# A change to a kernel

A Trainium2 kernel in Tile for eight cores. Each change is traced through the code before it is run; then its result is given, and at the end why.

## The inputs

From the reference program:

~~~python
kernel_name = 'mk_adj_resnorm_d1_adj_r2_423bc6'
~~~

The reference program's inputs, by name, type and shape, before any split over the cores:

~~~text
x: bfloat16 [16, 512, 384]
adj: bfloat16 [16, 512, 512]
L0_gnn_wq: bfloat16 [384, 384]
L0_gnn_bq: bfloat16 [384]
L0_gnn_wk: bfloat16 [384, 384]
L0_gnn_bk: bfloat16 [384]
L0_gnn_wv: bfloat16 [384, 384]
L0_gnn_bv: bfloat16 [384]
L0_gnn_wo: bfloat16 [384, 384]
L0_gnn_bo: bfloat16 [384]
L0_gnn_w1: bfloat16 [384, 1536]
L0_gnn_b1: bfloat16 [1536]
L0_gnn_w2: bfloat16 [1536, 384]
L0_gnn_b2: bfloat16 [384]
L0_gnn_alpha1: bfloat16 [384]
L0_gnn_gamma1: bfloat16 [384]
L0_gnn_alpha2: bfloat16 [384]
L0_gnn_gamma2: bfloat16 [384]
~~~

## The kernel

This version passes the check below.

~~~python
from contextlib import ExitStack
from concourse import bass, mybir
from concourse.libnrt import PhysicalAddress, get_dma_mask_from_physical, logical_to_physical_core_id
from concourse.masks import make_identity
AF = mybir.ActivationFunctionType
ALU = mybir.AluOpType
BF = mybir.dt.bfloat16
F32 = mybir.dt.float32
ET = mybir.EngineType
NB = 2
N = 512
D = 384
H = 8
DH = 48
F = 1536
KC = D // 128
FB = F // 128
TB = N // 128
EPS = 1e-6
LN_EPS = 1e-5
SCALE = DH ** -0.5
P = "L0_gnn_"
POOL_MULTS = ((0, 0, 1), (0, 0, 2), (0, 1, 0), (0, 1, 2), (0, 2, 0), (0, 2, 2), (0, 3, 0), (1, 0, 0), (1, 0, 2), (1, 1, 0), (1, 1, 2), (1, 2, 0), (1, 3, 0))
def input_shard_spec():
    c = ("core_a", "core_b", "hbm")
    return {"x": (c, None, None), "adj": (c, None, None)}
def _phys(logical, node):
    return logical_to_physical_core_id(logical, node, trn_type="TRN2")
class Kernel:
    def __init__(self, tc, ins, out):
        self.tc, self.nc, self.ins, self.out = tc, tc.nc, ins, out
    def mm(self, name):
        return self.ps.tile([128, 512], F32, name=name, tag="mm", bufs=3)
    def mmb(self, name):
        return self.ps.tile([128, 512], BF, name=name, tag="mm", bufs=3)
    def load_inputs(self):
        nc, ins, c = self.nc, self.ins, self.const
        self.x = [c.tile([128, TB, D], BF, name=f"x{b}") for b in range(NB)]
        self.adjTa = self.att.tile([128, NB, TB, N], BF, name="adjT")
        self.adjT = [self.adjTa[:, b] for b in range(NB)]
        self.xT = [c.tile([128, KC, N], BF, name=f"xT{b}") for b in range(NB)]
        self.ident = c.tile([128, 128], BF, name="ident")
        warm = c.tile([128, N], BF, name="warm")
        nc.vector.memset(warm[:], 0.0)
        self.warm = warm
        make_identity(nc, self.ident[:])
        q = nc.sync
        def lx(b):
            q.dma_start(out=self.x[b][:], in_=ins["x"][b].rearrange("(j p) d -> p j d", p=128))
        def la(b):
            q.dma_start_transpose(out=self.adjT[b], in_=ins["adj"][b])
        def lw(name, kc, n, pool=None, **kw):
            t = (c if pool is None else pool).tile([128, kc, n], BF, name=name, **kw)
            q.dma_start(out=t[:], in_=ins[P + name].rearrange("(c p) n -> p c n", p=128))
            return t
        for h in range(2):
            q.dma_start(out=self.x[0][:, 2 * h:2 * h + 2], in_=ins["x"][0, 256 * h:256 * h + 256].rearrange("(j p) d -> p j d", p=128))
        wq0 = lw("wq", KC, D, self.att)
        wk0 = lw("wk", KC, D, self.att)
        rows = [c.tile([32, 128], BF, name=f"rows{i}") for i in range(2)]
        self.rows = rows
        for t in rows:
            nc.vector.memset(t[:], 0.0)
        a = nc.scalar
        for i, nm in enumerate(("bq", "bk")):
            a.dma_start(
                out=rows[0][4 * i:4 * i + 4, :].rearrange("r (s e) -> r s e", s=2)[:, :, 0:DH],
                in_=ins[P + nm].rearrange("(r s e) -> r s e", s=2, e=DH),
            )
        for o, nm in ((0, "b1"), (12, "alpha1"), (15, "gamma1")):
            e = o + (FB if nm == "b1" else KC)
            a.dma_start(out=rows[1][o:e, :], in_=ins[P + nm].rearrange("(r e) -> r e", e=128))
        la(0)
        bc = {}
        for nm in ("bv", "bo", "gamma2", "b2", "alpha2", "alpha1", "gamma1"):
            bc[nm] = c.tile([128, D], BF, name=nm + "_bc")
        self.bc = bc
        def lbc(*nms):
            for nm in nms:
                q.dma_start(out=bc[nm][:], in_=ins[P + nm][:].partition_broadcast(128))
        self.wv = lw("wv", KC, D)
        lbc("bv")
        self.wo = lw("wo", KC, D)
        lbc("bo")
        q.dma_start_transpose(out=self.xT[1][:], in_=ins["x"][1])
        la(1)
        lx(1)
        lbc("gamma2", "alpha1", "gamma1", "b2", "alpha2")
        self.w1 = lw("w1", KC, F)
        self.w2 = lw("w2", FB, D)
        self.scratch = self.sm.tile([128, 1], F32, name="scratch")
        nc.scalar.activation(self.scratch[:], warm[:, 0:1], AF.Exp)
        wp = self.mm("warm_ps")
        for _ in range(5):
            nc.tensor.matmul(wp[:], lhsT=warm[:, 0:128], rhs=warm[:], start=True, stop=True)
        self.wq = c.tile([128, KC, H, 64], BF, name="wqp")
        self.wk = c.tile([128, KC, H, 64], BF, name="wkp")
        nc.vector.memset(self.wq[:, :, :, DH:64], 0.0)
        nc.vector.memset(self.wk[:, :, :, DH:64], 0.0)
        self.wraw = wq0, wk0
        self.cols = c.tile([128, 32], F32, name="cols")
        self.eps = c.tile([128, 3], F32, name="eps")
        nc.gpsimd.memset(self.eps[:, 2:3], -1.0)
        nc.gpsimd.memset(self.eps[:, 0:1], EPS)
        nc.gpsimd.memset(self.eps[:, 1:2], LN_EPS)
        self.nhalf = c.tile([128, TB], F32, name="nhalf")
        nc.vector.memset(self.nhalf[:], -0.5)
        self.ones = c.tile([128, 1], BF, name="ones")
        nc.vector.memset(self.ones[:], 1.0)
        self.chka = c.tile([128, NB, 34], F32, name="chk")
        self.chk = [self.chka[:, b] for b in range(NB)]
        self.amin = [c.tile([128, 2], F32, name=f"amin{b}") for b in range(NB)]
        self.x1T = [c.tile([128, KC, N], BF, name=f"x1T{b}") for b in range(NB)]
        self.hT = [c.tile([128, FB, N], BF, name=f"hT{b}") for b in range(NB)]
        self.ctxT = [c.tile([128, KC, N], BF, name=f"ctxT{b}") for b in range(NB)]
        self.g1b2 = c.tile([128, D], BF, name="g1b2")
        self.xr = [c.tile([128, TB, D], BF, name=f"xr{b}") for b in range(NB)]
        self.u = self.xr
        self.r = [c.tile([128, TB, D], BF, name=f"r{b}") for b in range(NB)]
        self.ctxa = c.tile([128, NB, TB, D], BF, name="ctx")
        self.ctx = [self.ctxa[:, b] for b in range(NB)]
        at = self.att
        self.qTa = at.tile([128, NB, H // 2, N], BF, name="qT")
        self.kTa = at.tile([128, NB, H // 2, N], BF, name="kT")
        self.qT = [self.qTa[:, b] for b in range(NB)]
        self.kT = [self.kTa[:, b] for b in range(NB)]
        self.expA = [at.tile([128, TB, N], BF, name=f"expA{b}") for b in range(NB)]
        self.vaa = at.tile([128, NB, TB, H, DH + 1], BF, name="va")
        self.va = [self.vaa[:, b] for b in range(NB)]
        for b in range(NB):
            nc.gpsimd.memset(self.va[b][:, :, :, DH:DH + 1], 1.0)
        self.Ps, self.es, self.f2, self.bok = {}, {}, {}, None
    def head(self):
        nc = self.nc
        ps = [self.mmb("xT_ps") for _ in range(KC)]
        for h in range(2):
            for i, p in enumerate(ps):
                for t in (2 * h, 2 * h + 1):
                    nc.tensor.transpose(p[:, t * 128:(t + 1) * 128], self.x[0][:, t, i * 128:(i + 1) * 128], self.ident[:])
        w = self.ps.tile([128, 2, 512], F32, name="s", tag="s", bufs=2)
        for _ in range(2):
            nc.tensor.matmul(w[:, 0], lhsT=self.warm[:, 0:128], rhs=self.warm[:], start=True, stop=True)
        for i, p in enumerate(ps):
            if i == 1:
                nc.scalar.copy(self.xT[0][:, i, :], p[:])
            else:
                nc.vector.tensor_copy(self.xT[0][:, i, :], p[:])
        self.pad(0, 0, 2)
        self.pad(0, 2, H)
        self.columns(0)
        self.pad(1, 0, 2)
        self.pad(1, 2, H)
    def pad(self, i, lo, hi):
        dst = (self.wq, self.wk)[i]
        src = self.wraw[i][:].rearrange("p c (h e) -> p c h e", e=DH)
        self.nc.vector.tensor_copy(dst[:, :, lo:hi, 0:DH], src[:, :, lo:hi, :])
    def columns(self, i):
        nc = self.nc
        pr = self.mmb("rows_ps")
        nc.tensor.transpose(pr[:, 0:32], self.rows[i][:], self.ident[0:32, 0:32])
        if i == 0:
            nc.vector.tensor_copy(self.cols[:, 0:8], pr[:, 0:8])
        else:
            nc.vector.tensor_copy(self.cols[:, 8:26], pr[:, 0:18])
    def consts_xr(self, b):
        for t in range(TB):
            self.nc.gpsimd.tensor_add(self.xr[b][:, t], self.x[b][:, t], self.bc["bo"][:])
    def consts_g1b2(self):
        self.nc.gpsimd.tensor_add(self.g1b2[:], self.bc["gamma1"][:], self.bc["b2"][:])
    def resid(self, b, t):
        nc = self.nc
        nc.vector.tensor_mul(self.u[b][:, t], self.r[b][:, t], self.bc["alpha1"][:])
        nc.vector.tensor_add(self.u[b][:, t], self.u[b][:, t], self.g1b2[:])
    def consts_xg(self, b):
        for t in range(TB):
            self.nc.gpsimd.tensor_add(self.x[b][:, t], self.x[b][:, t], self.bc["gamma2"][:])
    def qk(self, b, hp, which=(0, 1)):
        nc = self.nc
        for i in which:
            w, dst, col = ((self.wq, self.qT[b], 0), (self.wk, self.kT[b], 4))[i]
            p = self.mm("qk_ps")
            for c in range(KC):
                nc.tensor.matmul(p[:], lhsT=w[:, c, 2 * hp:2 * hp + 2, :].rearrange("p h e -> p (h e)"), rhs=self.xT[b][:, c, :], start=c == 0, stop=c == KC - 1)
            bias = self.cols[:, col + hp:col + hp + 1]
            if col and (b, hp) not in ((0, 1), (0, 2), (0, 3), (1, 0), (1, 1), (1, 2), (1, 3)):
                nc.scalar.activation(dst[:, hp, :], p[:], AF.Identity, bias=bias)
            else:
                nc.vector.tensor_scalar(out=dst[:, hp, :], in0=p[:], scalar1=bias, scalar2=1.0 if col else SCALE, op0=ALU.add, op1=ALU.mult)
    def expa(self, b, half):
        r = slice(2 * half, 2 * half + 2)
        self.nc.scalar.activation(self.expA[b][:, r, :], self.adjT[b][:, r, :], AF.Exp, accum_out=self.chk[b][:, 32 + half:33 + half])
    def v(self, b, t):
        nc = self.nc
        p = self.mm("v_ps")
        for c in range(KC):
            nc.tensor.matmul(p[:, 0:D], lhsT=self.xT[b][:, c, t * 128:(t + 1) * 128], rhs=self.wv[:, c, :], start=c == 0, stop=c == KC - 1)
        nc.vector.tensor_add(self.va[b][:, t, :, 0:DH], p[:, 0:D].rearrange("p (h e) -> p h e", e=DH), self.bc["bv"][:].rearrange("p (h e) -> p h e", e=DH))
    def score(self, b, hp, kb):
        nc = self.nc
        s = self.ps.tile([128, 2, 512], F32, name="s", tag="s", bufs=2)
        for hh in range(2):
            r = slice(64 * hh, 64 * hh + DH)
            nc.tensor.matmul(s[:, hh, :], lhsT=self.kT[b][r, hp, kb * 128:(kb + 1) * 128], rhs=self.qT[b][r, hp, :], start=True, stop=True)
        e = self.att.tile([128, 2, N], BF, name="e", bufs=8)
        nc.scalar.activation(e[:], s[:], AF.Exp)
        self.es[b, hp, kb] = e
    def mult(self, b, hp, kb):
        nc = self.nc
        pt = self.att.tile([128, 2, N], BF, name="pt", bufs=10)
        eng = nc.gpsimd if (b, hp, kb) in POOL_MULTS else nc.vector
        eng.tensor_mul(pt[:], self.es[b, hp, kb][:], self.expA[b][:, kb:kb + 1, :].to_broadcast([128, 2, N]))
        self.Ps[b, hp, kb] = pt
    def pv(self, b, hp, hh):
        nc = self.nc
        if hh == 0:
            self.pvt = self.ps.tile([128, 2, TB, DH + 1], F32, name="pv", tag="pv", bufs=1)
        pv = self.pvt
        if True:
            for t in range(TB):
                for i, kb in enumerate((1, 2, 0, 3)):
                    nc.tensor.matmul(pv[:, hh, t, :], lhsT=self.Ps[b, hp, kb][:, hh, t * 128:(t + 1) * 128], rhs=self.va[b][:, kb, 2 * hp + hh, :], start=i == 0, stop=i == TB - 1)
    def pv_rz(self, b, hp):
        self.rz = self.chk[b][:, 8 * hp:8 * hp + 8].rearrange("p (s t) -> p s t", s=2)
        self.nc.vector.reciprocal(self.rz, self.pvt[:, :, :, DH])
    def pv_norm(self, b, hp):
        nc, pv = self.nc, self.pvt
        nc.vector.tensor_mul(
            self.ctx[b][:, :, 2 * hp * DH:(2 * hp + 2) * DH].rearrange("p t (s e) -> p t s e", s=2),
            pv[:, :, :, 0:DH].rearrange("p s t e -> p t s e"),
            self.rz.rearrange("p s t -> p t s").unsqueeze(3).to_broadcast([128, TB, 2, DH]),
        )
    def pv_fin(self, b, hp):
        self.pv_rz(b, hp)
        self.pv_norm(b, hp)
    def adj_min(self, b, h):
        src = self.adjT[b][:, 2 * h:2 * h + 2].rearrange("p j k -> p (j k)")
        m = self.hT[1][:, 2 * h:2 * h + 2].rearrange("p j k -> p (j k)")
        self.nc.vector.tensor_scalar(out=m, in0=src, scalar1=-100.0, scalar2=100.0, op0=ALU.max, op1=ALU.min, accum_out=self.amin[b][:, h:h + 1])
    def bias_ok(self, b, h):
        nc, a = self.nc, self.amin[b][:, h:h + 1]
        o = self.const.tile([128, 1], F32, name=f"bok{b}{h}")
        if self.bok is None:
            nc.vector.tensor_scalar(out=o[:], in0=a, scalar1=-32.0, scalar2=None, op0=ALU.is_ge)
        else:
            nc.vector.scalar_tensor_tensor(out=o[:], in0=a, scalar=-32.0, in1=self.bok[:], op0=ALU.is_ge, op1=ALU.mult)
        self.bok = o
    def range_check(self):
        nc, sm = self.nc, self.sm
        hi = sm.tile([128, 1], F32, name="rzhi")
        lo = sm.tile([128, 1], F32, name="rzlo")
        t = sm.tile([128, 1], F32, name="rt")
        self.okm = self.const.tile([128, 1], BF, name="okm")
        rz = self.chka[:].rearrange("p b n -> p (b n)")
        nc.vector.tensor_reduce(out=hi[:], in_=rz, axis=mybir.AxisListType.X, op=ALU.max)
        nc.vector.tensor_reduce(out=lo[:], in_=rz, axis=mybir.AxisListType.X, op=ALU.min)
        self.bias_ok(1, 1)
        nc.vector.scalar_tensor_tensor(out=t[:], in0=hi[:], scalar=1e13, in1=self.bok[:], op0=ALU.is_le, op1=ALU.mult)
        nc.vector.scalar_tensor_tensor(out=self.okm[:], in0=lo[:], scalar=1e-30, in1=t[:], op0=ALU.is_ge, op1=ALU.mult)
    def safe_flag(self):
        nc = self.nc
        cnt = self.const.tile([1, 1], mybir.dt.int32, name="cnt")
        p = self.mm("ok_ps")
        nc.tensor.matmul(p[0:1, 0:1], lhsT=self.okm[:], rhs=self.ones[:], start=True, stop=True)
        nc.vector.tensor_copy(cnt[:], p[0:1, 0:1])
        return cnt
    def exact_attn(self):
        nc, at = self.nc, self.att
        qT = self.qTa[:].rearrange("p b g n -> p (b g n)")
        kT = self.kTa[:].rearrange("p b g n -> p (b g n)")
        va = self.vaa[:].rearrange("p b t h e -> p (b t) (h e)")
        ctx = self.ctxa[:].rearrange("p b t d -> p (b t d)")
        adj = self.adjTa[:].rearrange("p b j k -> p (b j k)")
        for b in range(NB):
            nc.sync.dma_start(out=self.adjT[b], in_=self.ins["adj"][b].rearrange("(j p) k -> p j k", p=128))
        E1 = DH + 1
        with self.tc.For_i(0, NB, 1) as b, self.tc.For_i(0, H // 2, 1) as i:
            qh = at.tile([64, 2 * N], BF, name="xq", bufs=1)
            kh = at.tile([64, 2 * N], BF, name="xk", bufs=1)
            vh = at.tile([128, TB, 2 * E1], BF, name="xv", bufs=1)
            for hh in range(2):
                r = slice(64 * hh, 64 * hh + DH)
                o = bass.ds(b * (H // 2 * N) + i * N, N)
                nc.vector.tensor_copy(qh[0:DH, hh * N:(hh + 1) * N], qT[r, o])
                nc.vector.tensor_copy(kh[0:DH, hh * N:(hh + 1) * N], kT[r, o])
            nc.vector.tensor_copy(vh[:], va[:, bass.ds(b * TB, TB), bass.ds(i * (2 * E1), 2 * E1)])
            with self.tc.For_i(0, TB, 1) as t:
                for hh in range(2):
                    s = self.mm("xs_ps")
                    nc.tensor.matmul(s[:], lhsT=qh[0:DH, bass.ds(t * 128 + hh * N, 128)], rhs=kh[0:DH, hh * N:(hh + 1) * N], start=True, stop=True)
                    sc = at.tile([128, N], F32, name="xsc", bufs=1)
                    nc.vector.tensor_add(sc[:], s[:], adj[:, bass.ds(b * (TB * N) + t * N, N)])
                    nm = self.sm.tile([128, 1], F32, name="xnm", bufs=2)
                    nc.vector.tensor_reduce(out=nm[:], in_=sc[:], axis=mybir.AxisListType.X, op=ALU.max, negate=True)
                    e = at.tile([128, N], BF, name="xe", bufs=1)
                    nc.scalar.activation(e[:], sc[:], AF.Exp, bias=nm[:, 0:1])
                    pp = self.mmb("xp_ps")
                    for kb in range(TB):
                        nc.tensor.transpose(pp[:, kb * 128:(kb + 1) * 128], e[:, kb * 128:(kb + 1) * 128], self.ident[:])
                    pT = at.tile([128, N], BF, name="xpT", bufs=1)
                    nc.vector.tensor_copy(pT[:], pp[:])
                    o = self.mm("xo_ps")
                    for kb in range(TB):
                        nc.tensor.matmul(o[:, 0:E1], lhsT=pT[:, kb * 128:(kb + 1) * 128], rhs=vh[:, kb, hh * E1:(hh + 1) * E1], start=kb == 0, stop=kb == TB - 1)
                    rz = self.sm.tile([128, 1], F32, name="xrz", bufs=2)
                    nc.vector.reciprocal(rz[:], o[:, DH:E1])
                    nc.vector.tensor_scalar_mul(ctx[:, bass.ds(b * (TB * D) + (t * D + (i * (2 * DH) + hh * DH)), DH)], o[:, 0:DH], rz[:, 0:1])
    def fallback(self, cnt, nf):
        flag = self.nc.values_load(cnt[:], min_val=0, max_val=128)
        with self.tc.If(flag < 128, preferred_fallthrough_block=False):
            self.exact_attn()
            for c in range(KC):
                self.ctxt(0, c)
            for c in range(KC - 1):
                self.ctxt(1, c)
            for h in range(2):
                for t in (2 * h, 2 * h + 1):
                    self.wo_mm(0, t)
                    self.wo_sq(0, t)
                self.wo_rs(0)
                self.wo_sc(0, h)
            self.x1t(0)
            for f in range(nf):
                self.ffn1(0, f)
    def rstd(self, ss, n, scale, eps, name):
        nc = self.nc
        v = self.sm.tile([128, TB], F32, name=name + "v", bufs=2)
        o = self.sm.tile([128, TB], F32, name=name + "o", bufs=2)
        nc.vector.tensor_scalar(out=v[:, 0:n], in0=ss, scalar1=scale, scalar2=eps, op0=ALU.mult, op1=ALU.add)
        nc.gpsimd.tensor_tensor(out=o[:, 0:n], in0=v[:, 0:n], in1=self.nhalf[:, 0:n], op=ALU.pow)
        return o
    def ctxt(self, b, c):
        nc = self.nc
        p = self.mmb("ctxT_ps")
        for t in range(TB):
            nc.tensor.transpose(p[:, t * 128:(t + 1) * 128], self.ctx[b][:, t, c * 128:(c + 1) * 128], self.ident[:])
        nc.vector.tensor_copy(self.ctxT[b][:, c, :], p[:])
    def wo_mm(self, b, t):
        nc, r, ctxT = self.nc, self.r[b], self.ctxT[b]
        p = self.mm("wo_ps")
        tok = slice(t * 128, (t + 1) * 128)
        for c in range(KC):
            nc.tensor.matmul(p[:, 0:D], lhsT=ctxT[:, c, tok], rhs=self.wo[:, c, :], start=c == 0, stop=c == KC - 1)
        nc.vector.tensor_add(r[:, t], p[:, 0:D], self.xr[b][:, t])
    def wo_sq(self, b, t):
        if t % 2 == 0:
            self.ss = self.sm.tile([128, 2], F32, name="ss", bufs=2)
        r, ss = self.r[b][:, t], self.ss[:, t % 2:t % 2 + 1]
        if (b, t) == (0, 0):
            junk = self.act.tile([128, D], BF, name="junkv", bufs=1)
            self.nc.vector.scalar_tensor_tensor(out=junk[:], in0=r, scalar=1.0, in1=r, op0=ALU.mult, op1=ALU.mult, accum_out=ss)
        else:
            junk = self.act.tile([128, D], BF, name="junk", tag="junk", bufs=1)
            self.nc.scalar.activation(junk[:], r, AF.Square, accum_out=ss)
    def wo_rs(self, b):
        self.rs = self.rstd(self.ss[:], 2, 1.0 / D, EPS, "rs1")
    def wo_sc(self, b, h):
        r = self.r[b]
        for i in range(2):
            self.nc.vector.tensor_scalar_mul(r[:, 2 * h + i], r[:, 2 * h + i], self.rs[:, i:i + 1])
    def x1t_mm(self, b, cs=range(KC)):
        nc = self.nc
        self.x1p = {}
        for c in cs:
            p = self.mmb("x1T_ps")
            for t in range(TB):
                nc.tensor.transpose(p[:, t * 128:(t + 1) * 128], self.r[b][:, t, c * 128:(c + 1) * 128], self.ident[:])
            self.x1p[c] = p
    def x1t_ev(self, b):
        for c, p in self.x1p.items():
            self.nc.vector.tensor_scalar(out=self.x1T[b][:, c, :], in0=p[:], scalar1=self.cols[:, 20 + c:21 + c], scalar2=self.cols[:, 23 + c:24 + c], op0=ALU.mult, op1=ALU.add)
    def x1t(self, b):
        self.x1t_mm(b)
        self.x1t_ev(b)
    def ffn1(self, b, f):
        nc = self.nc
        p = self.mm("f1_ps")
        for c in range(KC):
            self.f1_last = nc.tensor.matmul(p[:], lhsT=self.w1[:, c, f * 128:(f + 1) * 128], rhs=self.x1T[b][:, c, :], start=c == 0, stop=c == KC - 1)
        nc.scalar.activation(self.hT[b][:, f, :], p[:], AF.Silu, bias=self.cols[:, 8 + f:9 + f])
    def f2_mm(self, b, t):
        nc = self.nc
        p = self.mm("f2_ps")
        tok = slice(t * 128, (t + 1) * 128)
        if b:
            nc.tensor.matmul(p[:, 0:D], lhsT=self.ident[:], rhs=self.u[b][:, t], start=True, stop=False)
        for f in range(FB):
            nc.tensor.matmul(p[:, 0:D], lhsT=self.hT[b][:, f, tok], rhs=self.w2[:, f, :], start=f == 0 and not b, stop=f == FB - 1)
        self.f2[b, t] = p
    def xc_last(self):
        nc, sm, x = self.nc, self.sm, self.x[1][:, TB - 1]
        st = sm.tile([128, 6], F32, name="xst")
        self.xmv = sm.tile([128, 2], F32, name="xmv")
        nc.vector.bn_stats(out=st[:], in_=x)
        nc.vector.bn_aggr(out=self.xmv[:], in_=st[:])
        nc.vector.tensor_scalar(out=x, in0=x, scalar1=self.xmv[:, 0:1], scalar2=None, op0=ALU.subtract)
        self.lt2 = self.act.tile([128, D], BF, name="lt2", bufs=1)
        self.lst = sm.tile([128, 12], F32, name="lst")
        self.lss = sm.tile([128, 2], F32, name="lss")
        self.lc = sm.tile([128, 2], F32, name="lc")
    def last_mm(self, h):
        nc, t, b = self.nc, TB - 1, 1
        p = self.ps.tile([128, 2, 512], F32, name="s", tag="s", bufs=2)
        d = slice(h * D // 2, (h + 1) * D // 2)
        self.lp = p[:, 0, 0:D // 2]
        tok = slice(t * 128, (t + 1) * 128)
        nc.tensor.matmul(self.lp, lhsT=self.ident[:], rhs=self.u[b][:, t, d], start=True, stop=False)
        for f in range(FB):
            nc.tensor.matmul(self.lp, lhsT=self.hT[b][:, f, tok], rhs=self.w2[:, f, d], start=False, stop=f == FB - 1)
    def last_sq(self, h):
        nc, p = self.nc, self.lp
        d = slice(h * D // 2, (h + 1) * D // 2)
        junk = self.act.tile([128, D], BF, name="junk2", tag="junk", bufs=1)
        nc.vector.tensor_mul(self.lt2[:, d], p, self.bc["alpha2"][:, d])
        nc.scalar.activation(junk[:, d], p, AF.Square, accum_out=self.lss[:, h:h + 1])
        if h == 0:
            tx = self.act.tile([128, D // 2], F32, name="tx", bufs=1)
            nc.gpsimd.tensor_mul(tx[:], self.lt2[:, d], self.x[1][:, TB - 1, d])
            self.tx = tx
            self.lb = self.sm.tile([128, 1], F32, name="lb")
            nc.scalar.activation(self.lb[:], self.lss[:, 0:1], AF.Identity, scale=1.0 / D, bias=self.eps[:, 0:1])
        else:
            self.lsq = self.sm.tile([128, 1], F32, name="lsq")
            nc.scalar.activation(self.lsq[:], self.lss[:, 1:2], AF.Sqrt, scale=1.0 / D, bias=self.lb[:])
            nc.scalar.activation(self.tx[:], self.tx[:], AF.Identity, scale=2.0 / D, accum_out=self.lc[:, 0:1])
    def last_x(self):
        d = slice(D // 2, D)
        junkv = self.act.tile([128, D], BF, name="junkv", bufs=1)
        self.nc.vector.scalar_tensor_tensor(out=junkv[:, d], in0=self.lt2[:, d], scalar=2.0 / D, in1=self.x[1][:, TB - 1, d], op0=ALU.mult, op1=ALU.mult, accum_out=self.lc[:, 1:2])
    def last_bn(self, h):
        d = slice(h * D // 2, (h + 1) * D // 2)
        nc = self.nc
        nc.vector.bn_stats(out=self.lst[:, 6 * h:6 * h + 6], in_=self.lt2[:, d])
    def last_y(self, y):
        nc, sm = self.nc, self.sm
        n = [sm.tile([128, 1], F32, name=f"lw{i}") for i in range(7)]
        c, rs, w, v, m, q, o = (a[:] for a in n)
        mv = sm.tile([128, 2], F32, name="lmv")
        y0 = self.act.tile([128, D], BF, name="y0", bufs=3)
        nc.vector.bn_aggr(out=mv[:], in_=self.lst[:])
        nc.vector.tensor_add(c, self.lc[:, 0:1], self.lc[:, 1:2])
        nc.vector.reciprocal(rs, self.lsq[:])
        nc.vector.scalar_tensor_tensor(out=w, in0=mv[:, 1:2], scalar=rs, in1=c, op0=ALU.mult, op1=ALU.add)
        nc.scalar.activation(v, w, AF.Relu, scale=rs, bias=self.xmv[:, 1:2])
        nc.scalar.activation(q, v, AF.Sqrt, bias=self.eps[:, 1:2])
        nc.vector.scalar_tensor_tensor(out=y0[:], in0=self.lt2[:], scalar=rs, in1=self.x[1][:, TB - 1], op0=ALU.mult, op1=ALU.add)
        nc.vector.tensor_mul(m, mv[:, 0:1], rs)
        nc.vector.reciprocal(o, q)
        nc.vector.tensor_scalar(out=y, in0=y0[:], scalar1=m, scalar2=o, op0=ALU.subtract, op1=ALU.mult)
    def f2_sq(self, b, t):
        nc, p = self.nc, self.f2[b, t]
        src = p[:, 0:D]
        if not b:
            r2 = self.act.tile([128, D], BF, name="r2", bufs=2)
            nc.vector.tensor_add(r2[:], p[:, 0:D], self.u[b][:, t])
            src = r2[:]
        junk = self.act.tile([128, D], BF, name="junk2", tag="junk", bufs=1)
        ss = self.sm.tile([128, 1], F32, name="ss2", bufs=3)
        t2 = self.act.tile([128, D], BF, name="t2", bufs=3)
        nc.scalar.activation(junk[:], src, AF.Square, accum_out=ss[:])
        nc.vector.tensor_mul(t2[:], src, self.bc["alpha2"][:])
        self.f2[b, t] = t2, self.rsqrt_in(b, ss[:], 1.0 / D, 0, "rs2")
    def f2_r(self, b, t):
        t2, v = self.f2[b, t]
        self.f2[b, t] = t2, self.rsqrt_out(b, v, "rs2")
    def f2_y0(self, b, t):
        nc = self.nc
        t2, rs = self.f2[b, t]
        y0 = self.act.tile([128, D], BF, name="y0", bufs=3)
        nc.vector.scalar_tensor_tensor(out=y0[:], in0=t2[:], scalar=rs[:, 0:1], in1=self.x[b][:, t], op0=ALU.mult, op1=ALU.add)
        self.f2[b, t] = y0
        if (b, t) != (1, TB - 2):
            self.f2_bn(b, t)
            self.f2_var(b, t)
    def f2_bn(self, b, t):
        self.st = self.sm.tile([128, 6], F32, name="st", bufs=3)
        self.nc.vector.bn_stats(out=self.st[:], in_=self.f2[b, t][:])
    def f2_var(self, b, t):
        nc, y0 = self.nc, self.f2[b, t]
        mv = self.sm.tile([128, 2], F32, name="mv", bufs=3)
        nc.vector.bn_aggr(out=mv[:], in_=self.st[:])
        if b and t < TB - 2:
            v = self.sm.tile([128, 1], F32, name="rs3e", bufs=3)
            o = self.sm.tile([128, 1], F32, name="rs3q", bufs=3)
            nc.gpsimd.tensor_add(v[:], mv[:, 1:2], self.eps[:, 1:2])
            neg = self.sm.tile([128, 1], F32, name="neg", bufs=2)
            if t:
                nc.gpsimd.tensor_mul(neg[:], mv[:, 0:1], self.eps[:, 2:3])
            nc.gpsimd.tensor_tensor(out=o[:], in0=v[:], in1=self.nhalf[:, 0:1], op=ALU.pow)
            if t:
                n = self.sm.tile([128, 1], F32, name="nm", bufs=2)
                nc.gpsimd.tensor_mul(n[:], neg[:], o[:])
                mv = n
            self.f2[b, t] = y0, mv, o
        else:
            self.f2[b, t] = y0, mv, self.rsqrt_in(b, mv[:, 1:2], 1.0, 1, "rs3")
    def f2_y(self, b, t, y):
        y0, mv, v = self.f2.pop((b, t))
        rs = v if b and t < TB - 2 else self.rsqrt_out(b, v, "rs3")
        if (b, t) == (1, 1):
            self.nc.scalar.activation(y, y0[:], AF.Identity, scale=rs[:, 0:1], bias=mv[:])
            return
        self.nc.vector.tensor_scalar(out=y, in0=y0[:], scalar1=mv[:, 0:1], scalar2=rs[:, 0:1], op0=ALU.subtract, op1=ALU.mult)
    def rsqrt_in(self, b, ss, scale, e, name):
        nc = self.nc
        if b:
            v = self.sm.tile([128, 1], F32, name=name + "s", bufs=3)
            nc.scalar.activation(v[:], ss, AF.Sqrt, scale=scale, bias=self.eps[:, e:e + 1])
            return v
        return lambda: self.rstd(ss, 1, scale, (EPS, LN_EPS)[e], name)
    def rsqrt_out(self, b, v, name):
        if b:
            o = self.sm.tile([128, 1], F32, name=name + "r", bufs=3)
            self.nc.vector.reciprocal(o[:], v[:])
            return o
        return v
    def f2_pow(self, b, t):
        *a, v = self.f2[b, t]
        self.f2[b, t] = *a, v()
def kernel(tc, ins, outs):
    nc = tc.nc
    out = outs[0]
    pieces = [(0, 0, 2), (0, 2, 4)] + [(1, t, t + 1) for t in range(TB)]
    whole = slice(0, 128)
    parts = [[(whole, 1, 4), (whole, 4, 8)] if b else [(whole, 1, 8)] for b, _, _ in pieces]
    nparts = sum(map(len, parts))
    slot = [sum(map(len, parts[:i])) for i in range(len(pieces))]
    with (
        tc.sbuf_pool(name="const", bufs=1) as const,
        tc.sbuf_pool(name="act", bufs=1) as act,
        tc.sbuf_pool(name="sm", bufs=1) as sm,
        tc.psum_pool(name="ps", bufs=1) as ps,
        ExitStack() as stack,
    ):
        k = Kernel(tc, ins, out)
        k.const, k.act, k.sm, k.ps = const, act, sm, ps
        pid = nc.sync.partition_id()
        y = [const.tile([128, e - s, D], BF, name=f"y{i}") for i, (b, s, e) in enumerate(pieces)]
        attpool = tc.sbuf_pool(name="att", bufs=1)
        k.att = attpool.__enter__()
        k.load_inputs()
        def L(f, *args):
            return lambda: f(*args)
        def q(b, hp):
            return L(k.qk, b, hp, [0])
        def kk(b, hp):
            return L(k.qk, b, hp, [1])
        def v(b, t):
            return L(k.v, b, t)
        def pv(b, hp, hh):
            return L(k.pv, b, hp, hh)
        def fin(b, hp):
            return L(k.pv_fin, b, hp)
        def f1(b, f):
            return L(k.ffn1, b, f)
        def flag():
            k.cnt = k.safe_flag()
        def bind(f):
            return lambda *args: L(f, *args)
        wo, wosq, wors, wosc, ctxt, x1t, xr, xg, ea, u = map(bind, (
            k.wo_mm, k.wo_sq, k.wo_rs, k.wo_sc, k.ctxt, k.x1t, k.consts_xr, k.consts_xg, k.expa, k.resid,
        ))
        cols1, g1b2 = L(k.columns, 1), k.consts_g1b2
        M = None
        M14 = L(k.mult, 1, 3, 1)
        def warm():
            p = k.mm("warm_ps")
            for _ in range(3):
                nc.tensor.matmul(p[:], lhsT=k.warm[:, 0:128], rhs=k.warm[:], start=True, stop=True)
        steps = [
            [kk(0, 1), ea(0, 0), ea(0, 1), v(0, 0), q(0, 2), M, kk(0, 2), M],
            [v(0, 1), v(0, 2), M, v(0, 3), M],
            [q(0, 3), M, kk(0, 3), M, ea(1, 0)],
            [pv(0, 0, 0), M, pv(0, 0, 1), fin(0, 0), cols1, q(1, 0), M, ea(1, 1)],
            [kk(1, 0), M, q(1, 1), M],
            [pv(0, 1, 0), M, pv(0, 1, 1), fin(0, 1), kk(1, 1), M],
            [v(1, 0), M, v(1, 1), M, xr(0), L(k.adj_min, 1, 0)],
            [pv(0, 2, 0), pv(0, 2, 1), L(k.bias_ok, 1, 0), fin(0, 2), M, M, v(1, 2), v(1, 3)],
            [M, pv(0, 3, 0), pv(0, 3, 1), fin(0, 3), q(1, 2), M],
            [ctxt(0, 0), ctxt(0, 1), M, ctxt(0, 2), kk(1, 2), M],
            [wo(0, 0), M, q(1, 3), wo(0, 1), M],
            [pv(1, 0, 0), wosq(0, 0), M, pv(1, 0, 1), fin(1, 0), wosq(0, 1), kk(1, 3), M, wors(0)],
            [wo(0, 2), M, wo(0, 3), wosc(0, 0), M],
            [pv(1, 1, 0), wosq(0, 2), M, pv(1, 1, 1), wosq(0, 3), fin(1, 1), M, wors(0)],
            [ctxt(1, 0), M, pv(1, 2, 0), pv(1, 2, 1), wosc(0, 1), fin(1, 2), xr(1)],
            [L(k.x1t_mm, 0), L(k.x1t_ev, 0), M14, M, f1(0, 0), M, f1(0, 1)],
        ]
        nf = 6
        tail = [
            f1(0, 2), pv(1, 3, 0), pv(1, 3, 1), L(k.adj_min, 1, 1), L(k.pv_rz, 1, 3), k.range_check, f1(0, 3), f1(0, 4), flag, L(k.pv_norm, 1, 3), ctxt(1, 1), g1b2, f1(0, 5),
            L(lambda: k.fallback(k.cnt, nf)),
            ctxt(1, 2), f1(0, 6), xg(0),
            wo(1, 0), wosq(1, 0), wo(1, 1), wosq(1, 1), f1(0, 7), wors(1), wo(1, 2), wo(1, 3), wosc(1, 0), wosq(1, 2), wosq(1, 3), f1(0, 8), wors(1), u(0, 0),
            f1(0, 9), f1(0, 10), wosc(1, 1), u(0, 1), f1(0, 11), u(0, 2), u(0, 3),
        ]
        with tc.manual_schedule(engines={ET.PE, ET.DVE, ET.Activation, ET.Pool}):
            k.head()
            k.qk(0, 0)
            k.qk(0, 1, [0])
            for h in range(2):
                k.adj_min(0, h)
            for h in range(2):
                k.bias_ok(0, h)
            for i, w in enumerate(steps):
                b, hp, kb = i // 8, i // 2 % 4, i % 2 * 2
                k.score(b, hp, kb)
                k.score(b, hp, kb + 1)
                for step in w:
                    if step is M:
                        k.mult(b, hp, kb)
                        kb += 1
                    else:
                        step()
            for step in tail:
                step()
        attpool.__exit__(None, None, None)
        rxpool = stack.enter_context(tc.sbuf_pool(name="rxp", bufs=1))
        rx = [rxpool.tile([128, 7, e - s, D], BF, name=f"rx{i}") for i, (b, s, e) in enumerate(pieces)]
        with tc.collective(replica_groups=[list(range(8))], shared_outs=[t[:] for t in rx], sems=nparts + 1) as cc:
            def send(i, first=False):
                for arm in tc.SwitchCoreId([ET.Pool], n=256):
                    r = arm.logical % 8
                    base = arm.logical - r
                    if r == 0:
                        if first:
                            cc.wait_entry_barrier(synchronizes=[t[:] for t in rx])
                        continue
                    dp = _phys(base, arm.node_id_4)
                    pa = PhysicalAddress.from_phys(dp)
                    mask = get_dma_mask_from_physical(arm.pa.phys, dp)
                    for j, (p, lo, hi) in enumerate(parts[i]):
                        if lo <= r < hi:
                            cc.remote_dma(rx[i][p, r - 1], y[i][p], remote_sem=cc.sems[slot[i] + j], pid=pa.pnc, routing_id=pa.rid, dma_engine_mask=mask, local_sem=cc.sems[-1])
            mm, sq, rc, y0, fy, pw = map(bind, (k.f2_mm, k.f2_sq, k.f2_r, k.f2_y0, k.f2_y, k.f2_pow))
            xt, xe = map(bind, (k.x1t_mm, k.x1t_ev))
            def out_y(b, t):
                return fy(b, t, y[2 + t][:, 0] if b else y[t // 2][:, t % 2])
            phase = [
                mm(0, 0), xt(1, [0]), sq(0, 0), xe(1), pw(0, 0),
                mm(0, 1), xt(1, [1]), sq(0, 1), xe(1), y0(0, 0), pw(0, 0), pw(0, 1),
                mm(0, 2), xt(1, [2]), sq(0, 2), xe(1), out_y(0, 0), y0(0, 1), pw(0, 1), pw(0, 2),
                mm(0, 3), sq(0, 3), out_y(0, 1), L(send, 0, True), y0(0, 2), pw(0, 2), pw(0, 3),
                f1(1, 0), out_y(0, 2), y0(0, 3), pw(0, 3), xg(1), f1(1, 1), out_y(0, 3), L(send, 1),
                *(f1(1, f) for f in range(2, 6)), *(u(1, t) for t in range(TB)), k.xc_last, *(f1(1, f) for f in range(6, FB)),
                L(nc.scalar.activation, k.scratch[:], k.eps[:, 0:1], AF.Sqrt),
                mm(1, 0), sq(1, 0), rc(1, 0), y0(1, 0),
                *(s for t in range(1, TB - 1) for s in (mm(1, t), sq(1, t), rc(1, t), out_y(1, t - 1), L(send, 1 + t), y0(1, t))),
                L(k.last_mm, 0), L(k.last_sq, 0), L(k.f2_bn, 1, 2), L(k.last_bn, 0), L(k.f2_var, 1, 2), L(k.last_mm, 1), L(k.last_sq, 1), L(k.last_bn, 1),
                out_y(1, 2), L(send, 4), k.last_x, L(k.last_y, y[5][:, 0]), L(send, 5),
            ]
            with tc.manual_schedule(engines={ET.PE, ET.DVE, ET.Activation}):
                for step in phase:
                    step()
            for arm in tc.SwitchCoreId([ET.Pool], n=256):
                if arm.logical % 8:
                    base = arm.logical - arm.logical % 8
                    sent = get_dma_mask_from_physical(arm.pa.phys, _phys(base, arm.node_id_4)).bit_count()
                    sent *= sum(lo <= arm.logical % 8 < hi for ps in parts for _, lo, hi in ps)
                    cc.wait_inc(cc.sems[-1], sent, acquire_for_writing=[t[:] for t in y], block_collective=True)
                    continue
                bits = [get_dma_mask_from_physical(_phys(arm.logical + s, arm.node_id_4), arm.pa.phys).bit_count() for s in range(8)]
                for i in range(len(pieces)):
                    for j, (p, lo, hi) in enumerate(parts[i]):
                        cc.wait_inc(cc.sems[slot[i] + j], sum(bits[lo:hi]), acquire=[rx[i][p, lo - 1:hi - 1]])
        o4 = out.rearrange("(r b) (j p) d -> b p r j d", b=NB, p=128)
        with tc.If(pid == 0, preferred_fallthrough_block=True):
            for i, (b, s, e) in enumerate(pieces):
                for j in range(s, e):
                    nc.sync.dma_start(out=o4[b, :, 0, j], in_=y[i][:, j - s])
                    for p, lo, hi in parts[i]:
                        nc.sync.dma_start(out=o4[b, p, lo:hi, j], in_=rx[i][p, lo - 1:hi - 1, j - s])
~~~

## The check

Each version is built for the chip and then run in the instruction-level simulator with its race detector on. The run must end, and the outputs must be finite and agree with the reference within bounds. A version can fail by a data race, a semaphore race, a deadlock, NaN or inf, wrong values, a read of memory that it has not written, or a refusal by the build. The simulator fills memory that was never written with NaN and refuses most reads of bytes that still belong to an earlier tile. Tile gives a tile its slot at its first write; tiles of one tag take their slots in the order in which the code first writes them, while other ready work may be reordered; a deadlock over slots is found when the kernel is built.

## Change 1, to the kernel above

~~~diff
--- before.py
+++ after.py
@@ -99,8 +99,7 @@
         nc.vector.memset(self.wk[:, :, :, DH:64], 0.0)
         self.wraw = wq0, wk0
         self.cols = c.tile([128, 32], F32, name="cols")
-        self.eps = c.tile([128, 3], F32, name="eps")
-        nc.gpsimd.memset(self.eps[:, 2:3], -1.0)
+        self.eps = c.tile([128, 2], F32, name="eps")
         nc.gpsimd.memset(self.eps[:, 0:1], EPS)
         nc.gpsimd.memset(self.eps[:, 1:2], LN_EPS)
         self.nhalf = c.tile([128, TB], F32, name="nhalf")
@@ -393,35 +392,48 @@
         nc.vector.bn_stats(out=st[:], in_=x)
         nc.vector.bn_aggr(out=self.xmv[:], in_=st[:])
         nc.vector.tensor_scalar(out=x, in0=x, scalar1=self.xmv[:, 0:1], scalar2=None, op0=ALU.subtract)
-        self.lt2 = self.act.tile([128, D], BF, name="lt2", bufs=1)
         self.lst = sm.tile([128, 12], F32, name="lst")
-        self.lss = sm.tile([128, 2], F32, name="lss")
         self.lc = sm.tile([128, 2], F32, name="lc")
-    def last_mm(self, h):
-        nc, t, b = self.nc, TB - 1, 1
-        p = self.ps.tile([128, 2, 512], F32, name="s", tag="s", bufs=2)
+    def h_mm(self, t, h):
+        nc, b = self.nc, 1
+        if h:
+            p = self.mm("f2h_ps")[:, 0:D // 2]
+        else:
+            p = self.ps.tile([128, 2, 512], F32, name="s", tag="s", bufs=2)[:, 0, 0:D // 2]
         d = slice(h * D // 2, (h + 1) * D // 2)
-        self.lp = p[:, 0, 0:D // 2]
         tok = slice(t * 128, (t + 1) * 128)
-        nc.tensor.matmul(self.lp, lhsT=self.ident[:], rhs=self.u[b][:, t, d], start=True, stop=False)
+        nc.tensor.matmul(p, lhsT=self.ident[:], rhs=self.u[b][:, t, d], start=True, stop=False)
         for f in range(FB):
-            nc.tensor.matmul(self.lp, lhsT=self.hT[b][:, f, tok], rhs=self.w2[:, f, d], start=False, stop=f == FB - 1)
-    def last_sq(self, h):
-        nc, p = self.nc, self.lp
+            nc.tensor.matmul(p, lhsT=self.hT[b][:, f, tok], rhs=self.w2[:, f, d], start=False, stop=f == FB - 1)
+        self.hp = p
+    def h_sq(self, t, h):
+        nc, p = self.nc, self.hp
         d = slice(h * D // 2, (h + 1) * D // 2)
+        if h == 0:
+            self.lss = self.sm.tile([128, 2], F32, name="lss", bufs=2)
+            self.lb = self.sm.tile([128, 1], F32, name="lb", bufs=2)
+            self.lt2 = self.act.tile([128, D], BF, name="lt2", bufs=2)
         junk = self.act.tile([128, D], BF, name="junk2", tag="junk", bufs=1)
-        nc.vector.tensor_mul(self.lt2[:, d], p, self.bc["alpha2"][:, d])
+        last = t == TB - 1
+        if last:
+            nc.vector.tensor_mul(self.lt2[:, d], p, self.bc["alpha2"][:, d])
         nc.scalar.activation(junk[:, d], p, AF.Square, accum_out=self.lss[:, h:h + 1])
+        if not last:
+            nc.vector.tensor_mul(self.lt2[:, d], p, self.bc["alpha2"][:, d])
         if h == 0:
-            tx = self.act.tile([128, D // 2], F32, name="tx", bufs=1)
-            nc.gpsimd.tensor_mul(tx[:], self.lt2[:, d], self.x[1][:, TB - 1, d])
-            self.tx = tx
-            self.lb = self.sm.tile([128, 1], F32, name="lb")
             nc.scalar.activation(self.lb[:], self.lss[:, 0:1], AF.Identity, scale=1.0 / D, bias=self.eps[:, 0:1])
+            if last:
+                self.tx = self.act.tile([128, D // 2], F32, name="tx", bufs=1)
+                nc.gpsimd.tensor_mul(self.tx[:], self.lt2[:, d], self.x[1][:, t, d])
         else:
-            self.lsq = self.sm.tile([128, 1], F32, name="lsq")
-            nc.scalar.activation(self.lsq[:], self.lss[:, 1:2], AF.Sqrt, scale=1.0 / D, bias=self.lb[:])
-            nc.scalar.activation(self.tx[:], self.tx[:], AF.Identity, scale=2.0 / D, accum_out=self.lc[:, 0:1])
+            v = self.lsq = self.sm.tile([128, 1], F32, name="lsq", bufs=2)
+            nc.scalar.activation(v[:], self.lss[:, 1:2], AF.Sqrt, scale=1.0 / D, bias=self.lb[:])
+            self.f2[1, t] = self.lt2, v
+            if last:
+                nc.scalar.activation(self.tx[:], self.tx[:], AF.Identity, scale=2.0 / D, accum_out=self.lc[:, 0:1])
+    def last_rs(self):
+        self.lrs = self.sm.tile([128, 1], F32, name="lrs")
+        self.nc.vector.reciprocal(self.lrs[:], self.lsq[:])
     def last_x(self):
         d = slice(D // 2, D)
         junkv = self.act.tile([128, D], BF, name="junkv", bufs=1)
@@ -432,13 +444,13 @@
         nc.vector.bn_stats(out=self.lst[:, 6 * h:6 * h + 6], in_=self.lt2[:, d])
     def last_y(self, y):
         nc, sm = self.nc, self.sm
-        n = [sm.tile([128, 1], F32, name=f"lw{i}") for i in range(7)]
-        c, rs, w, v, m, q, o = (a[:] for a in n)
+        n = [sm.tile([128, 1], F32, name=f"lw{i}") for i in range(6)]
+        c, w, v, m, q, o = (a[:] for a in n)
+        rs = self.lrs[:]
         mv = sm.tile([128, 2], F32, name="lmv")
         y0 = self.act.tile([128, D], BF, name="y0", bufs=3)
         nc.vector.bn_aggr(out=mv[:], in_=self.lst[:])
         nc.vector.tensor_add(c, self.lc[:, 0:1], self.lc[:, 1:2])
-        nc.vector.reciprocal(rs, self.lsq[:])
         nc.vector.scalar_tensor_tensor(out=w, in0=mv[:, 1:2], scalar=rs, in1=c, op0=ALU.mult, op1=ALU.add)
         nc.scalar.activation(v, w, AF.Relu, scale=rs, bias=self.xmv[:, 1:2])
         nc.scalar.activation(q, v, AF.Sqrt, bias=self.eps[:, 1:2])
@@ -482,23 +494,13 @@
             v = self.sm.tile([128, 1], F32, name="rs3e", bufs=3)
             o = self.sm.tile([128, 1], F32, name="rs3q", bufs=3)
             nc.gpsimd.tensor_add(v[:], mv[:, 1:2], self.eps[:, 1:2])
-            neg = self.sm.tile([128, 1], F32, name="neg", bufs=2)
-            if t:
-                nc.gpsimd.tensor_mul(neg[:], mv[:, 0:1], self.eps[:, 2:3])
             nc.gpsimd.tensor_tensor(out=o[:], in0=v[:], in1=self.nhalf[:, 0:1], op=ALU.pow)
-            if t:
-                n = self.sm.tile([128, 1], F32, name="nm", bufs=2)
-                nc.gpsimd.tensor_mul(n[:], neg[:], o[:])
-                mv = n
             self.f2[b, t] = y0, mv, o
         else:
             self.f2[b, t] = y0, mv, self.rsqrt_in(b, mv[:, 1:2], 1.0, 1, "rs3")
     def f2_y(self, b, t, y):
         y0, mv, v = self.f2.pop((b, t))
         rs = v if b and t < TB - 2 else self.rsqrt_out(b, v, "rs3")
-        if (b, t) == (1, 1):
-            self.nc.scalar.activation(y, y0[:], AF.Identity, scale=rs[:, 0:1], bias=mv[:])
-            return
         self.nc.vector.tensor_scalar(out=y, in0=y0[:], scalar1=mv[:, 0:1], scalar2=rs[:, 0:1], op0=ALU.subtract, op1=ALU.mult)
     def rsqrt_in(self, b, ss, scale, e, name):
         nc = self.nc
@@ -631,7 +633,7 @@
                         if lo <= r < hi:
                             cc.remote_dma(rx[i][p, r - 1], y[i][p], remote_sem=cc.sems[slot[i] + j], pid=pa.pnc, routing_id=pa.rid, dma_engine_mask=mask, local_sem=cc.sems[-1])
             mm, sq, rc, y0, fy, pw = map(bind, (k.f2_mm, k.f2_sq, k.f2_r, k.f2_y0, k.f2_y, k.f2_pow))
-            xt, xe = map(bind, (k.x1t_mm, k.x1t_ev))
+            xt, xe, hm, hs = map(bind, (k.x1t_mm, k.x1t_ev, k.h_mm, k.h_sq))
             def out_y(b, t):
                 return fy(b, t, y[2 + t][:, 0] if b else y[t // 2][:, t % 2])
             phase = [
@@ -642,10 +644,11 @@
                 f1(1, 0), out_y(0, 2), y0(0, 3), pw(0, 3), xg(1), f1(1, 1), out_y(0, 3), L(send, 1),
                 *(f1(1, f) for f in range(2, 6)), *(u(1, t) for t in range(TB)), k.xc_last, *(f1(1, f) for f in range(6, FB)),
                 L(nc.scalar.activation, k.scratch[:], k.eps[:, 0:1], AF.Sqrt),
-                mm(1, 0), sq(1, 0), rc(1, 0), y0(1, 0),
-                *(s for t in range(1, TB - 1) for s in (mm(1, t), sq(1, t), rc(1, t), out_y(1, t - 1), L(send, 1 + t), y0(1, t))),
-                L(k.last_mm, 0), L(k.last_sq, 0), L(k.f2_bn, 1, 2), L(k.last_bn, 0), L(k.f2_var, 1, 2), L(k.last_mm, 1), L(k.last_sq, 1), L(k.last_bn, 1),
-                out_y(1, 2), L(send, 4), k.last_x, L(k.last_y, y[5][:, 0]), L(send, 5),
+                hm(0, 0), hs(0, 0), hm(0, 1), hs(0, 1), rc(1, 0), y0(1, 0),
+                hm(1, 0), hs(1, 0), hm(1, 1), hs(1, 1), rc(1, 1), out_y(1, 0), L(send, 2), y0(1, 1),
+                hm(2, 0), hs(2, 0), hm(2, 1), hs(2, 1), rc(1, 2), out_y(1, 1), L(send, 3), y0(1, 2),
+                hm(3, 0), hs(3, 0), L(k.f2_bn, 1, 2), L(k.last_bn, 0), L(k.f2_var, 1, 2), hm(3, 1), hs(3, 1), L(k.last_bn, 1),
+                out_y(1, 2), L(send, 4), k.last_rs, k.last_x, L(k.last_y, y[5][:, 0]), L(send, 5),
             ]
             with tc.manual_schedule(engines={ET.PE, ET.DVE, ET.Activation}):
                 for step in phase:
~~~

### Trace

1. Hunks in order.
 - `eps` narrows from three columns to two, and the -1.0 memset goes.
 - `xc_last` stops making `lt2` and `lss`.
 - `last_mm`/`last_sq` become `h_mm(t, h)`/`h_sq(t, h)`. Half 0 uses PSUM tag `s`, half 1 uses tag `mm`. `lss`, `lb`, `lsq` and `lt2` get `bufs=2`; `last_rs` makes `lrs`.
 - `last_y` has six `lw` tiles and takes `rs` from `lrs`.
 - `f2_var` loses `neg` and `nm`; `f2_y` loses its ScalarE branch.
 - The phase list splits tokens 0 to 2 of batch 1 into halves.

2. Does anything still read `eps[:, 2:3]`? The only reader was the removed `neg` multiply. Remaining reads are columns 0 and 1 (`EPS`, `LN_EPS`), both still memset.

3. PSUM. Tag `mm` has 3 banks, `s` has 2 x 2 banks and `pv` one (2*4*49*4 = 1568 bytes): 8 in all, unchanged. Each half's group has 1 + 12 matmuls: identity with `start=True`, then `start=False` up to `f == FB - 1`. Its output is 192 fp32 = 768 bytes at the head of its own bank, so no other open group loses its written bits. At t=0, `s` takes slot 0, at t=1 slot 1, at t=2 slot 0 again, whose readers were in `hs(0, 0)`, earlier on both queues. The `mm` slots follow `f1_ps` in the same manner. `self.hp` is overwritten only after the matching `hs` has been traced.

4. ScalarE and VectorE read one bank in `h_sq`. For t<3 `Square` comes first, then `tensor_mul`; for t=3 the reverse. Both access one tile, so Tile orders the pair. Each VectorE multiply has one PSUM input and one SBUF input (`alpha2`), which is legal.

5. Names and first writes. At t=0, h=0, `lss`, `lb` and `lt2` are created. `accum_out=self.lss[:, 0:1]` writes before `lb` reads it; h=1 writes column 1 before `Sqrt` reads it with `bias=self.lb[:]`. The result is sqrt(s1/D + s0/D + EPS), the right root. `self.f2[1, t] = self.lt2, v` feeds `f2_r`, which unpacks `t2, v` and replaces v by its reciprocal; `f2_y0` reads both columns of `lt2`, each half written. At t=3 `last_bn(0)` runs after `hs(3, 0)`, so `self.lt2` is already the fourth tile.

6. Can the two-slot tags block? `lt2` at t=2 takes the slot of t=0, last read by `y0(1, 0)`, issued before `hm(1, 0)`. At t=3 it takes the slot of t=1, last read by `y0(1, 1)`, before `hm(2, 0)`. `lsq` at t=2 waits for `rc(1, 0)`, also earlier. `lss` and `lb` are used by ScalarE alone. No cycle.

7. The end of the list. VectorE runs mul h0, `f2_bn`, `last_bn(0)`, the aggregate, mul h1, `last_bn(1)`, `out_y(1, 2)`, `last_rs`, `last_x`, `last_y`. ScalarE runs Square, `lb`, the `rs3` root, then the h1 Square, `lsq` and the `tx` sum. The root needs the aggregate, which needs only earlier work; `lrs` needs `lsq`, which needs only the h1 bank. `tx` is written by GpSimd before the ScalarE sum reads it, and GpSimd touches SBUF only. The run order closes.

8. Values in `f2_y(1, 1)`: formerly y0*rs + (-mean*rs); now (y0 - mean)*rs on VectorE with `mv[:, 0:1]` and `o`. Algebraically equal, and `mv` is no longer rebound.

9. Space. `lt2` grows by one [128, 384] bf16 slot, 768 bytes per partition. Is there room while `att` is open? `const`, `act` and `sm` were entered earlier and stay open. Sum in bytes per partition, each tile padded to 32.
 - `const` large: x 6144, xT 6144, ident 256, warm 1024, rows 512, seven broadcasts 5376, wv and wo 4608, w1 and w2 18432, padded wq and wk 6144, x1T 6144, hT 24576, ctxT 6144, g1b2 768, xr, r and ctx 18432, y 6144 = 110848.
 - `const` small: cols 128, eps 32, nhalf 32, ones 32, chk 288, amin 64, four bok 128, okm 32, cnt 32 = 768. Together 111616.
 - `att`: adjT 8192, raw weights 4608, qT and kT 16384, expA 8192, va 6272, e 8*2048 = 16384, pt 10*2048 = 20480, xq and xk 4096, xv 800, xsc 2048, xe and xpT 2048 = 89504.

10. `act` before: junk 768, junkv 768, lt2 768, tx 768, y0 2304, r2 1536, t2 2304 = 9216; after, 9984. `t2` keeps three slots because batch 0 still uses it.
 `sm` before is about 2208. The change adds 32 each for `lss`, `lb`, `lsq` and `lrs`; it drops 32 for one `lw`, 128 for `neg` and `nm`, and 96 for `rs2s`, which no call makes any more. After: 2080.

11. Totals. Before: 111616 + 89504 + 9216 + 2208 = 212544. After: 111616 + 89504 + 9984 + 2080 = 213184. The Trainium skill's SBUF page gives 224 KiB active less 16 KiB of descriptor scratch, about 208 KiB = 212992. The old sum fits with 448 bytes to spare; the new one is over by 192. The net growth of 640 exceeds the slack.

12. Could the second `lt2` slot lie in the bytes `att` frees? It is first written after `attpool.__exit__`, but it belongs to `act`, opened before `att` and holding fixed slots per tag. The printed lines do not show how the builder places a pool's late tags. The old total ending within 448 bytes of the limit fits a reservation for the pool's whole life.

13. Weighing. Dataflow, slots, banks and arithmetic close. The one fault found is space: the second `lt2` buffer carries the per-partition total past the usable SBUF by 192 bytes, to be met at build time before anything runs. The doubt is the padding and the placement of late `act` slots. The forecast is a refusal by the build for want of SBUF space.

Verdict before the run: the build refuses it (chance of passing: 42 in 100).

### Result

The version was refused by the build.

~~~text
ValueError: Not enough space for pool "att" with 87.40625 kb per partition, max_allocated=0 in MemoryType.SB. There was 87.0625 kb per partition left
Pool allocated at kernel.py:627
~~~

## Trying a fix

Step 9 names the fault: `lt2` with `bufs=2` adds 768 bytes while `att` is open. The message's 87.40625 kb is step 9's 89504 for `att`; 87.0625 kb leaves 89152, so 352 are short, against step 11's 192. Batch 1 no longer calls `f2_sq`, and batch 0 holds at most two `t2` tiles at once, so the third `t2` slot can go.

~~~diff
--- before.py
+++ after.py
@@ -468,5 +468,5 @@
         junk = self.act.tile([128, D], BF, name="junk2", tag="junk", bufs=1)
         ss = self.sm.tile([128, 1], F32, name="ss2", bufs=3)
-        t2 = self.act.tile([128, D], BF, name="t2", bufs=3)
+        t2 = self.act.tile([128, D], BF, name="t2", bufs=2)
         nc.scalar.activation(junk[:], src, AF.Square, accum_out=ss[:])
         nc.vector.tensor_mul(t2[:], src, self.bc["alpha2"][:])
~~~

Dropping one `t2` slot frees 768 bytes against a shortage of 352, leaving 416. The new risk is slot reuse: `sq(0, 2)` needs the slot that `y0(0, 0)` read, and `sq(0, 3)` the one that `y0(0, 1)` read. Both readers stand earlier in VectorE's order, and neither needs the later product, so no cycle forms. What remains is a fault in the half-token path that the refusal hid; its banks, slots and values traced clean. Chance of passing: 90 in 100.

The patched version passed the check.

The pass shows that the 768 bytes freed were enough and that the refusal hid no second fault that the check finds; the figure of 352 comes from the message alone. No chip ran the patched version. The patch cures the fault for the check. It gives up the third `t2` slot of batch 0, but VectorE alone writes and reads these tiles, in an order the code fixes, and every part of the change stays. The 416 bytes left are computed, not reported by the run.

## Why change 1 failed

The rule comes from the message together with the count of the printed tiles: a pool must fit in what the pools still open around it leave, and their slots count in full whenever they are first written. `lt2` is first written only after `attpool.__exit__`, yet its second slot counted against `att`. Before the change, slack protected these lines: `act` and `sm` together grew by 640 and 352 bytes were missing, so 288 had been free.

On a chip. The build refuses this version, so no program exists and nothing reaches a chip.

The trace in hindsight. The forecast of a refusal was right, by the right cause; steps 9 to 11 decided it. Step 11 is false in two figures: "448 bytes to spare" was 288, and "over by 192" was 352. Steps 12 and 13 repeat one each. Step 7 says that `lsq` needs only the h1 bank; it also reads `lb`, made from half 0, which ScalarE writes earlier in its order, so the run order still closes. The sums of the printed tiles, 212544 and 213184, recount correctly, as do `att` at 89504 and the growth of 640. Set against 212992 bytes, the message implies 160 bytes more in use than those tiles hold; the printed lines do not show where. Step 12 left the placement of late `act` slots open. The result settles it: they are reserved while `att` is open. The refused version never ran, so steps 3 to 8 were first tested by the pass of the patched version, which differs from it only in the `t2` slot count.

To carry over. When a change adds a buffer to a pool opened before a nearly full one, add up the pools in bytes per partition, counting the tag's slots even if they are first written after the full pool closes. Margins of a few hundred bytes can be off by space the printed tiles do not show.
